# A change to a kernel

A Trainium2 kernel in Tile. Each change is traced through the code before it is run; then its result is given, and at the end why.

## The inputs

The reference program's inputs, by name, type and shape:

~~~text
x: float32 [2, 1024, 256]
cond_1024: float32 [2, 256]
L0_cond_Wx: float32 [256, 1024]
L0_cond_Wh: float32 [256, 1024]
L0_cond_b: float32 [1024]
L1_cond_W_router: float32 [8, 512]
L1_cond_router_bias: float32 [8]
L1_cond_s_w1: float32 [2, 512, 256]
L1_cond_s_w3: float32 [2, 512, 256]
L1_cond_s_w2: float32 [2, 256, 512]
L1_cond_r_w1: float32 [8, 256, 256]
L1_cond_r_w2: float32 [8, 256, 256]
~~~

## The kernel

This version passes the check below.

~~~python
from collections import deque
from contextlib import ExitStack
import concourse.bass as bass
import concourse.tile as tile
from concourse import mybir
from concourse.masks import make_identity
from concourse._compat import with_exitstack
F32 = mybir.dt.float32
BF16 = mybir.dt.bfloat16
AF = mybir.ActivationFunctionType
ALU = mybir.AluOpType
AX = mybir.AxisListType
PSUM = bass.MemoryType.PSUM
P = 128
N = 2
T = 1024
D = 256
K = D // P
Q = 4
ROWS = P // Q
TB = ROWS // N
E = 8
HR = 256
NS = 2
HS = 512
TOP_K = 2
GROUPS = [128] * 7 + [64] * 2
FILL_BANKS = 2
ROOM = 2
OUT_SCALE = 1.0 / (NS + TOP_K)
RSQRT2 = 0.7071067811865476
BLOCKS = [(0, 0, 0, 128), (0, 1, 0, 64), (1, 0, 0, 128), (0, 1, 64, 128), (1, 1, 0, 128)]
class Fill:
    def __init__(self):
        self.pe, self.act, self.dve = deque(), deque(), deque()
        self.step = 0
        self.banks = FILL_BANKS
    def add(self, queue, cost, fn, lag):
        queue.append((self.step + lag, cost, fn))
    def to_act(self, cost, fn, lag=0):
        self.add(self.act, cost, fn, lag)
    def to_dve(self, cost, fn, lag=1):
        self.add(self.dve, cost, fn, lag)
    def run(self, queue, budget):
        while queue and queue[0][0] <= self.step and queue[0][1] <= budget:
            _, cost, fn = queue.popleft()
            budget -= cost
            fn()
    def run_pe(self, count):
        done = 0
        while done < count and self.pe and self.pe[0][0] <= self.banks:
            opens, fn = self.pe.popleft()
            self.banks -= opens
            fn()
            done += 1
        return done
    def let_go(self):
        self.banks += 1
@with_exitstack
def lstm_moe_kernel(
    ctx: ExitStack,
    tc: tile.TileContext,
    xT: bass.AP,
    condT: bass.AP,
    wx: bass.AP,
    wh: bass.AP,
    b: bass.AP,
    wrT: bass.AP,
    rbias: bass.AP,
    s_w1T: bass.AP,
    s_w3T: bass.AP,
    s_w2T: bass.AP,
    r_w1T: bass.AP,
    r_w2T: bass.AP,
    out: bass.AP,
):
    nc = tc.nc
    const = ctx.enter_context(tc.tile_pool(name="const", bufs=1))
    wx_sb = const.tile([P, K, 4 * D], F32, name="wx_sb")
    wh_sb = const.tile([P, K, 4 * D], F32, name="wh_sb")
    cond_sb = const.tile([P, K, N], F32, name="cond_sb")
    xT_sb = const.tile([P, K, T, N], F32, name="xT_sb")
    b_sb = const.tile([P, 4 * D], F32, name="b_sb")
    one_sb = const.tile([P, ROWS], F32, name="one_sb")
    nc.vector.memset(b_sb, 0.0)
    nc.vector.memset(one_sb, 0.0)
    nc.vector.memset(one_sb[0:1, :], 1.0)
    xT_v = xT.rearrange("(k p) t n -> p k t n", p=P)
    nc.sync.dma_start(out=b_sb[0:1, :], in_=b)
    nc.sync.dma_start(out=cond_sb, in_=condT.rearrange("(k p) n -> p k n", p=P))
    for k in range(K):
        nc.sync.dma_start(out=wx_sb[:, k, :], in_=wx[k * P : (k + 1) * P, :])
        nc.scalar.dma_start(out=wh_sb[:, k, :], in_=wh[k * P : (k + 1) * P, :])
    for q in range(4):
        for k in range(K):
            cols = slice(q * T // 4, (q + 1) * T // 4)
            nc.sync.dma_start(out=xT_sb[:, k, cols, :], in_=xT_v[:, k, cols, :])
    wr_sb = const.tile([P, 2 * K, E], F32, name="wr_sb")
    rb_sb = const.tile([P, E], F32, name="rb_sb")
    w1_sb = const.tile([P, K, NS * HS], F32, name="w1_sb")
    w3_sb = const.tile([P, K, NS * HS], F32, name="w3_sb")
    w2_sb = const.tile([P, NS * HS // P, D], F32, name="w2_sb")
    r1_sb = const.tile([P, K, E * HR], F32, name="r1_sb")
    r2_sb = const.tile([P, E * HR // P, D], F32, name="r2_sb")
    nc.sync.dma_start(out=wr_sb, in_=wrT.rearrange("(k p) e -> p k e", p=P))
    nc.sync.dma_start(out=rb_sb, in_=rbias.to_broadcast([P, E]))
    nc.sync.dma_start(out=w1_sb, in_=s_w1T.rearrange("(k p) f -> p k f", p=P))
    nc.sync.dma_start(out=w3_sb, in_=s_w3T.rearrange("(k p) f -> p k f", p=P))
    nc.sync.dma_start(out=w2_sb, in_=s_w2T.rearrange("(c p) d -> p c d", p=P))
    nc.sync.dma_start(out=r1_sb, in_=r_w1T.rearrange("(k p) f -> p k f", p=P))
    nc.sync.dma_start(out=r2_sb, in_=r_w2T.rearrange("(c p) d -> p c d", p=P))
    SHARED = OUT_SCALE / NS
    ident = const.tile([P, P], F32, name="ident")
    make_identity(nc, ident)
    ident_s = const.tile([P, P], F32, name="ident_s")
    nc.vector.tensor_scalar(ident_s, ident, 1.0 / SHARED, None, ALU.mult)
    rev = const.tile([P, E], F32, name="rev")
    nc.gpsimd.iota(
        rev,
        pattern=[[-1, E]],
        base=E,
        channel_multiplier=0,
        allow_small_or_imprecise_dtypes=True,
    )
    x2T = const.tile([P, K, T, N], F32, name="x2T")
    gates_ps = ctx.enter_context(tc.tile_pool(name="gates_ps", bufs=2, space=PSUM))
    fill_ps = ctx.enter_context(tc.tile_pool(name="fill_ps", bufs=FILL_BANKS, space=PSUM))
    cells_ps = ctx.enter_context(tc.tile_pool(name="cells_ps", bufs=1, space=PSUM))
    stepp = ctx.enter_context(tc.tile_pool(name="step", bufs=3))
    stepsp = ctx.enter_context(tc.tile_pool(name="steps", bufs=2))
    hidden = ctx.enter_context(tc.tile_pool(name="hidden", bufs=1))
    work = ctx.enter_context(tc.tile_pool(name="work", bufs=3))
    route = ctx.enter_context(tc.tile_pool(name="route", bufs=2))
    fill = Fill()
    busy_x = const.tile([P, 2 * P], F32, name="busy_x")
    nc.vector.memset(busy_x, 0.0)
    cond_lg = const.tile([P, E], F32, name="cond_lg")
    x2 = x2T.rearrange("p k t n -> p k (t n)")
    out_tn = out.rearrange("n t d -> t n d")
    def condition_scores():
        cond_b = const.tile([P, K, P // N, N], F32, name="cond_b")
        nc.vector.tensor_copy(
            cond_b, cond_sb.unsqueeze(2).to_broadcast([P, K, P // N, N])
        )
        lg = fill_ps.tile([P, 2, 256], F32, name="ps_f")[:, :, :E]
        for k in range(K):
            nc.tensor.matmul(
                lg[:, 0, :], cond_b[:, k].rearrange("p s n -> p (s n)"), wr_sb[:, K + k, :],
                start=(k == 0), stop=(k == K - 1),
            )
        nc.vector.tensor_copy(cond_lg, lg[:, 0, :])
    def experts(t0, S):
        W = N * S
        NT = W // P
        mov = [x2[:, k, N * t0 : N * t0 + W] for k in range(K)]
        st = {}
        def lhs(k, i):
            return toks(mov[k], i)
        def toks(a, i):
            return a[:, i * P : (i + 1) * P]
        def scores(i):
            if i == 0:
                st["lg"] = fill_ps.tile([P, 2, 256], F32, name="ps_f")[:, :, :E]
            for k in range(K):
                nc.tensor.matmul(
                    st["lg"][:, i, :], lhs(k, i), wr_sb[:, k, :],
                    start=(k == 0), stop=(k == K - 1),
                )
            if i == NT - 1:
                fill.to_dve(0.2, add_condition)
        def big(name):
            return route.tile([P, NT, E], F32, name=name)
        def small(name):
            return route.tile([P, NT], F32, name=name)
        def wide(a):
            return a.unsqueeze(2).to_broadcast([P, NT, E])
        def add_condition():
            st["z"] = big("z")
            nc.vector.tensor_add(
                st["z"], st["lg"][:, :NT, :], cond_lg.unsqueeze(1).to_broadcast([P, NT, E])
            )
            fill.let_go()
            fill.to_act(0.25, squash, lag=1)
        def squash():
            st["s"] = big("s")
            nc.scalar.activation(st["s"], st["z"], AF.Sigmoid)
            for fn in choose():
                fill.to_dve(0.18, fn)
        def choose():
            s = st["s"]
            rev_w = rev.unsqueeze(1).to_broadcast([P, NT, E])
            ops = []
            sel0 = big("sel")
            ops.append(lambda: nc.vector.tensor_tensor(
                sel0, s, rb_sb.unsqueeze(1).to_broadcast([P, NT, E]), ALU.add))
            sel = sel0
            hots = []
            for j in range(TOP_K):
                m, eq, pos = small(f"m{j}"), big(f"eq{j}"), big(f"pos{j}")
                first, hot = small(f"first{j}"), big(f"hot{j}")
                ops.append(lambda m=m, sel=sel: nc.vector.tensor_reduce(m, sel, AX.X, ALU.max))
                ops.append(lambda eq=eq, sel=sel, m=m: nc.vector.tensor_tensor(
                    eq, sel, wide(m), ALU.is_equal))
                ops.append(lambda pos=pos, eq=eq: nc.vector.tensor_tensor(pos, eq, rev_w, ALU.mult))
                ops.append(lambda first=first, pos=pos: nc.vector.tensor_reduce(
                    first, pos, AX.X, ALU.max))
                ops.append(lambda hot=hot, pos=pos, first=first: nc.vector.tensor_tensor(
                    hot, pos, wide(first), ALU.is_equal))
                hots.append(hot)
                if j + 1 < TOP_K:
                    left = big(f"left{j}")
                    ops.append(lambda left=left, hot=hot, sel=sel: nc.vector.scalar_tensor_tensor(
                        left, hot, -3.0e38, sel, ALU.mult, ALU.add))
                    sel = left
            hot, picked = big("hot"), big("picked")
            den, ok, den_e, rec = small("den"), small("ok"), small("den_e"), small("rec")
            rec_ok, even = small("rec_ok"), small("even")
            scaled, evened, gate = big("scaled"), big("evened"), big("gate")
            st["gate"] = gate
            g = OUT_SCALE / 2
            ops += [
                lambda: nc.vector.tensor_add(hot, hots[0], hots[1]),
                lambda: nc.vector.tensor_mul(picked, hot, s),
                lambda: nc.vector.tensor_reduce(den, picked, AX.X, ALU.add),
                lambda: nc.vector.tensor_scalar(ok, den, 1e-9, None, ALU.is_gt),
                lambda: nc.vector.tensor_scalar(den_e, den, 1e-9, None, ALU.add),
                lambda: nc.vector.reciprocal(rec, den_e),
                lambda: nc.vector.scalar_tensor_tensor(rec_ok, rec, g, ok, ALU.mult, ALU.mult),
                lambda: nc.vector.tensor_scalar(
                    even, ok, -g / TOP_K, g / TOP_K, ALU.mult, ALU.add),
                lambda: nc.vector.tensor_tensor(scaled, picked, wide(rec_ok), ALU.mult),
                lambda: nc.vector.tensor_tensor(evened, hot, wide(even), ALU.mult),
                lambda: nc.vector.tensor_add(gate, scaled, evened),
            ]
            return ops
        def up_product(ps, half, w, c, k):
            nc.tensor.matmul(
                ps[:, half, :W], w[:, k, c * P : (c + 1) * P], mov[k],
                start=(k == 0), stop=(k == K - 1), skip_group_check=True,
            )
        def shared_up(c, i):
            if i == 0:
                if c == 0:
                    st["h_s"] = hidden.tile([P, NS * HS // P, N * P], F32, name="h_s")
                st["up"] = fill_ps.tile([P, 2, 256], F32, name="ps_f")
            up_product(st["up"], i // K, w3_sb if i // K else w1_sb, c, i % K)
            if i == 2 * K - 1:
                ps = st["up"]
                fill.to_act(0.4, lambda: shared_act(c, ps))
        def shared_act(c, ps):
            sg = work.tile([P, N * P], F32, name="sg")
            nc.scalar.activation(sg[:, :W], ps[:, 0, :W], AF.Sigmoid)
            y = work.tile([P, N * P], F32, name="y")
            fill.to_dve(0.4, lambda: nc.vector.tensor_mul(y[:, :W], ps[:, 0, :W], sg[:, :W]))
            fill.to_dve(0.4, lambda: shared_gate(c, ps, y))
        def shared_gate(c, ps, y):
            nc.vector.tensor_mul(st["h_s"][:, c, :W], ps[:, 1, :W], y[:, :W])
            fill.let_go()
        def routed_up(c2, i):
            if i == 0:
                if c2 == 0:
                    st["h_r"] = hidden.tile([P, E * HR // P, N * P], F32, name="h_r")
                st["up"] = fill_ps.tile([P, 2, 256], F32, name="ps_f")
            up_product(st["up"], i // K, r1_sb, 2 * c2 + i // K, i % K)
            if i == 2 * K - 1:
                ps = st["up"]
                fill.to_act(0.65, lambda: routed_act(c2, ps))
        def routed_act(c2, ps):
            er = work.tile([P, 2, N * P], F32, name="er")
            nc.scalar.activation(er[:, :, :W], ps[:, :, :W], AF.Erf, scale=RSQRT2)
            for half in range(2):
                fill.to_dve(0.45, lambda half=half: routed_gate(c2, half, ps, er))
        def routed_gate(c2, half, ps, er):
            nc.vector.scalar_tensor_tensor(
                st["h_r"][:, 2 * c2 + half, :W], er[:, half, :W], 1.0, ps[:, half, :W],
                ALU.add, ALU.mult,
            )
            if half:
                fill.let_go()
        def shared_down(i, c):
            if c < 0:
                st["down"] = fill_ps.tile([P, 2, 256], F32, name="ps_f")
                x_kqj = st["down"][:, 0, :].rearrange("p (q k j) -> p k q j", q=Q, k=K)
                for k in range(K):
                    nc.tensor.matmul(
                        x_kqj[:, k], lhs(k, i), ident_s,
                        start=(k == 0), stop=False, skip_group_check=True,
                    )
                return
            last = c == NS * HS // P - 1
            nc.tensor.matmul(
                st["down"][:, 0, :], toks(st["h_s"][:, c, :], i), w2_sb[:, c, :],
                start=False, stop=last, skip_group_check=True,
            )
            if last:
                ps = st["down"]
                fill.to_dve(0.45, lambda: begin_sum(i, ps))
        def begin_sum(i, ps):
            st["acc", i] = work.tile([P, D], F32, name="acc")
            nc.vector.tensor_scalar(st["acc", i], ps[:, 0, :], SHARED, None, ALU.mult)
            fill.let_go()
        def routed_down(i, e2, j):
            if j == 0:
                st["down"] = fill_ps.tile([P, 2, 256], F32, name="ps_f")
            ps, half, h = st["down"], j // (HR // P), j % (HR // P)
            c = (2 * e2 + half) * (HR // P) + h
            nc.tensor.matmul(
                ps[:, half, :], toks(st["h_r"][:, c, :], i), r2_sb[:, c, :],
                start=(h == 0), stop=(h == HR // P - 1), skip_group_check=True,
            )
            if j == 2 * (HR // P) - 1:
                for half in range(2):
                    fill.to_dve(0.5, lambda half=half: add_expert(i, 2 * e2 + half, ps[:, half, :]))
        def add_expert(i, e, ps):
            acc = st["acc", i]
            nc.vector.scalar_tensor_tensor(
                acc, ps, st["gate"][:, i, e : e + 1], acc, ALU.mult, ALU.add
            )
            if e % 2:
                fill.let_go()
            if e == E - 1:
                t = t0 + i * (P // N)
                nc.sync.dma_start(out=out_tn[t : t + P // N], in_=acc)
        units = [(int(i == 0), lambda i=i: scores(i)) for i in range(NT)]
        for c in range(NS * HS // P):
            units += [(int(i == 0), lambda c=c, i=i: shared_up(c, i)) for i in range(2 * K)]
        for c2 in range(E * HR // P // 2):
            units += [(int(i == 0), lambda c2=c2, i=i: routed_up(c2, i)) for i in range(2 * K)]
        for i in range(NT):
            units += [
                (int(c < 0), lambda i=i, c=c: shared_down(i, c))
                for c in range(-1, NS * HS // P)
            ]
            for e2 in range(E // 2):
                units += [
                    (int(j == 0), lambda i=i, e2=e2, j=j: routed_down(i, e2, j))
                    for j in range(2 * (HR // P))
                ]
        fill.pe.extend(units)
    SLOT = K * ROWS
    DIAG = SLOT + N
    hs, diags = [], []
    for i in range(2):
        flat = const.tile([P, TB * DIAG], F32, name=f"h{i}")
        nc.gpsimd.memset(flat, 0.0)
        hs.append(flat[:, : TB * SLOT].rearrange("p (u k r) -> p u k r", k=K, r=ROWS))
        diags.append(flat.rearrange("p (u s) -> p u s", s=DIAG)[:, :, :SLOT])
    def h_at(t):
        return hs[t // TB % 2][:, t % TB]
    def h_cols(t):
        u = t % TB
        return h_at(t)[:, :, N * u : N * (u + 1)]
    def project(ps, grp, k):
        for m in range(K):
            for q in range(Q):
                cols = slice(q * D + m * P, q * D + (m + 1) * P)
                nc.tensor.matmul(
                    ps[m][q * ROWS : (q + 1) * ROWS],
                    one_sb if k < 0 else xT_sb[:, k, grp * TB : (grp + 1) * TB, :],
                    b_sb[:, cols] if k < 0 else wx_sb[:, k, cols],
                    start=(k < 0),
                    stop=False,
                    skip_group_check=True,
                )
    def gates_tile():
        tiles = [gates_ps.tile([P, 4, P], F32, name=f"ps{m}") for m in range(K)]
        return [a[:, 0] for a in tiles], [a[:, 1] for a in tiles], tiles[0][:, 2:]
    def residual(grp, u0, u1):
        t0 = grp * TB - 1
        nc.gpsimd.tensor_add(
            x2T[:, :, t0 + u0 : t0 + u1, :],
            xT_sb[:, :, t0 + u0 : t0 + u1, :],
            diags[grp % 2][:, u0:u1].rearrange("p u (k r) -> p k u r", r=ROWS)[:, :, :, :N],
        )
    ends, e0 = {}, 0
    for S in GROUPS:
        ends[e0 + S - 1] = (e0, S)
        e0 += S
    assert e0 == T
    nc.vector.tensor_copy(h_cols(0), cond_sb)
    zero = const.tile([P, TB, K, N], F32, name="zero")
    nc.vector.memset(zero, 0.0)
    def results():
        flat = stepsp.tile([P, TB, K, 9 * N], F32, name="results")
        sgm = flat[:, :, :, : 6 * N].rearrange("p u m (a n z) -> p u m a n z", n=N, z=2)
        gf = flat[:, :, :, 6 * N : 8 * N].rearrange("p u m (n z) -> p u m n z", z=2)
        for m in range(K):
            nc.scalar.activation(sgm[:, :, m, 0, :, 0], zero[:, :, m], AF.Copy)
        return sgm, gf, flat[:, :, :, 8 * N :]
    nxt_results = results()
    cells = [cells_ps.tile([P, 2, N, 2], F32, name=f"c{m}") for m in range(K)]
    c_prev = [cells[m][:, 1] for m in range(K)]
    for m in range(K):
        nc.vector.memset(cells[m], 0.0)
    nxt, nxt_turned, _ = gates_tile()
    for k in range(-1, K):
        project(nxt, 0, k)
    condition_scores()
    due = 0
    for t in range(T):
        fill.step = t
        grp, u = divmod(t, TB)
        if u == 0:
            ps, turned = nxt, nxt_turned
            nxt, nxt_turned, busy = gates_tile()
            sgm, gf, tnh = nxt_results
        for k, m, c0, c1 in BLOCKS:
            for q in range(Q):
                nc.tensor.matmul(
                    ps[m][q * ROWS : (q + 1) * ROWS][:, c0:c1],
                    h_at(t)[:, k, :],
                    wh_sb[:, k, q * D + m * P + c0 : q * D + m * P + c1],
                    start=False,
                    stop=(u == TB - 1 and k == K - 1),
                    skip_group_check=True,
                )
        ahead = t + TB < T and u in (1, 6, 11)
        if ahead:
            project(nxt, grp + 1, u // 5 - 1)
        left = max(1, due - t)
        done = fill.run_pe(-(-len(fill.pe) // left))
        for _ in range(ROOM - done - ahead):
            nc.tensor.matmul(
                busy.rearrange("p a j -> p (a j)"), busy_x[:, :P], busy_x,
                start=(u == 0), stop=False, skip_group_check=True,
            )
        rows = slice(N * u, N * (u + 1))
        gT = [turned[m].rearrange("p (a r) -> p a r", r=ROWS) for m in range(K)]
        c_new = [cells[m][:, t % 2] for m in range(K)]
        seen = [stepp.tile([P, N], F32, name=f"seen{m}") for m in range(K)]
        def transpose(m):
            nc.vector.transpose(turned[m], ps[m])
        def squash(m):
            nc.scalar.activation(sgm[:, u, m, :, :, 1], gT[m][:, 0:3, rows], AF.Sigmoid)
            nc.scalar.activation(gf[:, u, m, :, 0], gT[m][:, 3, rows], AF.Tanh)
        def forget(m):
            nc.vector.tensor_mul(gf[:, u, m, :, 1], sgm[:, u, m, 1, :, 1], c_prev[m][:, :, 1])
        def cell(m):
            nc.vector.tensor_copy(seen[m], gf[:, u, m, :, 0])
            nc.vector.tensor_tensor_scan(
                c_new[m].rearrange("p n z -> p (n z)"),
                sgm[:, u, m, 0].rearrange("p n z -> p (n z)"),
                gf[:, u, m].rearrange("p n z -> p (n z)"),
                0.0, ALU.mult, ALU.add,
            )
        def squash_cell(m):
            nc.scalar.activation(tnh[:, u, m], c_new[m][:, :, 1], AF.Tanh)
        def output(m):
            nc.vector.tensor_mul(h_cols(t + 1)[:, m], sgm[:, u, m, 2, :, 1], tnh[:, u, m])
        for fn in (transpose, squash):
            for m in range(K):
                fn(m)
        for m in range(K):
            forget(m)
            cell(m)
            squash_cell(m)
        for m in range(K):
            output(m)
        if u == TB // 2 and t + TB < T:
            nxt_results = results()
        else:
            fill.run(fill.act, 1.0)
        c_prev = c_new
        if u == TB - 1:
            residual(grp, int(grp == 0 or t - TB in ends), TB)
        if t in ends:
            residual(grp + 1, 0, 1)
            if t == T - 1:
                drain(fill)
            t0, S = ends[t]
            experts(t0, S)
            due = t + S
        if u == TB // 2 and t > TB:
            met = stepp.tile([P, 1], F32, name="met")
            nc.vector.tensor_copy(met, x2T[:, 0, t - u - 2, :1])
        fill.run(fill.dve, 0.5)
    drain(fill)
def drain(fill):
    while fill.pe or fill.act or fill.dve:
        fill.step += 1
        fill.run_pe(4)
        fill.run(fill.act, 100.0)
        fill.run(fill.dve, 100.0)
def kernel(
    x,
    cond_1024,
    L0_cond_Wx,
    L0_cond_Wh,
    L0_cond_b,
    L1_cond_W_router,
    L1_cond_router_bias,
    L1_cond_s_w1,
    L1_cond_s_w3,
    L1_cond_s_w2,
    L1_cond_r_w1,
    L1_cond_r_w2,
):
    import numpy as np
    import concourse.bacc as bacc
    from concourse.bass_utils import run_bass_kernel_spmd
    def units(w):
        w = np.asarray(w)
        return w.reshape(Q, K, ROWS, -1).swapaxes(0, 1).reshape(w.shape)
    def gates(w):
        w = np.asarray(w)
        return w.reshape(-1, 4, Q, K, ROWS).transpose(0, 2, 3, 1, 4).reshape(w.shape)
    def up(w):
        return units(np.asarray(w).transpose(2, 0, 1).reshape(D, -1))
    def down(w):
        return np.asarray(w).transpose(0, 2, 1).reshape(-1, D)
    wr = np.asarray(L1_cond_W_router).T
    ins = {
        "xT": units(np.asarray(x).transpose(2, 1, 0)),
        "condT": units(np.asarray(cond_1024).T),
        "wx": gates(units(L0_cond_Wx)),
        "wh": gates(units(L0_cond_Wh)),
        "b": gates(np.asarray(L0_cond_b).reshape(1, -1)),
        "wrT": np.concatenate([units(wr[:D]), units(wr[D:])]),
        "rbias": np.asarray(L1_cond_router_bias).reshape(1, -1),
        "s_w1T": up(L1_cond_s_w1),
        "s_w3T": up(L1_cond_s_w3),
        "s_w2T": down(L1_cond_s_w2),
        "r_w1T": up(L1_cond_r_w1),
        "r_w2T": down(L1_cond_r_w2),
    }
    nc = bacc.Bacc("TRN2", target_bir_lowering=False, num_devices=1)
    arrays, args = {}, []
    for name, a in ins.items():
        a = np.ascontiguousarray(a)
        arrays[f"in_{name}_dram"] = a
        args.append(
            nc.dram_tensor(
                f"in_{name}_dram", a.shape, mybir.dt.from_np(a.dtype), kind="ExternalInput"
            ).ap()
        )
    args.append(nc.dram_tensor("out_dram", (N, T, D), F32, kind="ExternalOutput").ap())
    with tile.TileContext(nc) as tc:
        with tc.manual_schedule():
            lstm_moe_kernel(tc, *args)
    r = run_bass_kernel_spmd(nc, [arrays], core_ids=[0])
    return r.results[0]["out_dram"]
~~~

## The check

Each version is built for the chip and then run in the instruction-level simulator with its race detector on. The run must end, and the outputs must be finite and agree with the reference within bounds. A version can fail by a data race, a semaphore race, a deadlock, NaN or inf, wrong values, a read of memory that it has not written, or a refusal by the build. The simulator fills memory that was never written with NaN and refuses most reads of bytes that still belong to an earlier tile. Tile gives a tile its slot at its first write; tiles of one tag take their slots in the order in which the code first writes them, while other ready work may be reordered; a deadlock over slots is found when the kernel is built.

## Change 1, to the kernel above

~~~diff
--- before.py
+++ after.py
@@ -33,6 +33,8 @@
 class Fill:
     def __init__(self):
         self.pe, self.act, self.dve = deque(), deque(), deque()
+        self.aside = deque()
+        self.last = False
         self.step = 0
         self.banks = FILL_BANKS
     def add(self, queue, cost, fn, lag):
@@ -41,6 +43,14 @@
         self.add(self.act, cost, fn, lag)
     def to_dve(self, cost, fn, lag=1):
         self.add(self.dve, cost, fn, lag)
+    def to_aside(self, cost, fn):
+        if self.last:
+            self.aside.append(fn)
+        else:
+            self.to_dve(cost, fn)
+    def run_aside(self, count):
+        for _ in range(min(count, len(self.aside))):
+            self.aside.popleft()()
     def run(self, queue, budget):
         while queue and queue[0][0] <= self.step and queue[0][1] <= budget:
             _, cost, fn = queue.popleft()
@@ -86,14 +96,17 @@
     nc.vector.memset(one_sb, 0.0)
     nc.vector.memset(one_sb[0:1, :], 1.0)
     xT_v = xT.rearrange("(k p) t n -> p k t n", p=P)
+    FIRST = 16
     nc.sync.dma_start(out=b_sb[0:1, :], in_=b)
+    for k in range(K):
+        nc.scalar.dma_start(out=wx_sb[:, k, :], in_=wx[k * P : (k + 1) * P, :])
+        nc.sync.dma_start(out=xT_sb[:, k, :FIRST, :], in_=xT_v[:, k, :FIRST, :])
     nc.sync.dma_start(out=cond_sb, in_=condT.rearrange("(k p) n -> p k n", p=P))
     for k in range(K):
-        nc.sync.dma_start(out=wx_sb[:, k, :], in_=wx[k * P : (k + 1) * P, :])
-        nc.scalar.dma_start(out=wh_sb[:, k, :], in_=wh[k * P : (k + 1) * P, :])
+        nc.sync.dma_start(out=wh_sb[:, k, :], in_=wh[k * P : (k + 1) * P, :])
     for q in range(4):
         for k in range(K):
-            cols = slice(q * T // 4, (q + 1) * T // 4)
+            cols = slice(max(FIRST, q * T // 4), (q + 1) * T // 4)
             nc.sync.dma_start(out=xT_sb[:, k, cols, :], in_=xT_v[:, k, cols, :])
     wr_sb = const.tile([P, 2 * K, E], F32, name="wr_sb")
     rb_sb = const.tile([P, E], F32, name="rb_sb")
@@ -132,6 +145,14 @@
     work = ctx.enter_context(tc.tile_pool(name="work", bufs=3))
     route = ctx.enter_context(tc.tile_pool(name="route", bufs=2))
     fill = Fill()
+    def bank():
+        if fill.last:
+            pool, name = behind[0]
+            behind.rotate(-1)
+        else:
+            pool, name = fill_ps, "ps_f"
+        return pool.tile([P, 2, 256], F32, name=name)
+    behind = deque([(gates_ps, "ps0"), (fill_ps, "ps_f"), (gates_ps, "ps1")])
     busy_x = const.tile([P, 2 * P], F32, name="busy_x")
     nc.vector.memset(busy_x, 0.0)
     cond_lg = const.tile([P, E], F32, name="cond_lg")
@@ -142,7 +163,7 @@
         nc.vector.tensor_copy(
             cond_b, cond_sb.unsqueeze(2).to_broadcast([P, K, P // N, N])
         )
-        lg = fill_ps.tile([P, 2, 256], F32, name="ps_f")[:, :, :E]
+        lg = bank()[:, :, :E]
         for k in range(K):
             nc.tensor.matmul(
                 lg[:, 0, :], cond_b[:, k].rearrange("p s n -> p (s n)"), wr_sb[:, K + k, :],
@@ -154,13 +175,14 @@
         NT = W // P
         mov = [x2[:, k, N * t0 : N * t0 + W] for k in range(K)]
         st = {}
+        piece = 0.4 if W > P else 0.25
         def lhs(k, i):
             return toks(mov[k], i)
         def toks(a, i):
             return a[:, i * P : (i + 1) * P]
         def scores(i):
             if i == 0:
-                st["lg"] = fill_ps.tile([P, 2, 256], F32, name="ps_f")[:, :, :E]
+                st["lg"] = bank()[:, :, :E]
             for k in range(K):
                 nc.tensor.matmul(
                     st["lg"][:, i, :], lhs(k, i), wr_sb[:, k, :],
@@ -185,7 +207,7 @@
             st["s"] = big("s")
             nc.scalar.activation(st["s"], st["z"], AF.Sigmoid)
             for fn in choose():
-                fill.to_dve(0.18, fn)
+                fill.to_aside(0.18, fn)
         def choose():
             s = st["s"]
             rev_w = rev.unsqueeze(1).to_broadcast([P, NT, E])
@@ -234,15 +256,17 @@
             ]
             return ops
         def up_product(ps, half, w, c, k):
-            nc.tensor.matmul(
-                ps[:, half, :W], w[:, k, c * P : (c + 1) * P], mov[k],
-                start=(k == 0), stop=(k == K - 1), skip_group_check=True,
-            )
+            rows = P if W > P else ROWS
+            for r in range(0, P, rows):
+                nc.tensor.matmul(
+                    ps[r : r + rows, half, :W], w[:, k, c * P + r : c * P + r + rows], mov[k],
+                    start=(k == 0), stop=(k == K - 1), skip_group_check=True,
+                )
         def shared_up(c, i):
             if i == 0:
                 if c == 0:
                     st["h_s"] = hidden.tile([P, NS * HS // P, N * P], F32, name="h_s")
-                st["up"] = fill_ps.tile([P, 2, 256], F32, name="ps_f")
+                st["up"] = bank()
             up_product(st["up"], i // K, w3_sb if i // K else w1_sb, c, i % K)
             if i == 2 * K - 1:
                 ps = st["up"]
@@ -251,8 +275,8 @@
             sg = work.tile([P, N * P], F32, name="sg")
             nc.scalar.activation(sg[:, :W], ps[:, 0, :W], AF.Sigmoid)
             y = work.tile([P, N * P], F32, name="y")
-            fill.to_dve(0.4, lambda: nc.vector.tensor_mul(y[:, :W], ps[:, 0, :W], sg[:, :W]))
-            fill.to_dve(0.4, lambda: shared_gate(c, ps, y))
+            fill.to_dve(piece, lambda: nc.vector.tensor_mul(y[:, :W], ps[:, 0, :W], sg[:, :W]))
+            fill.to_dve(piece, lambda: shared_gate(c, ps, y))
         def shared_gate(c, ps, y):
             nc.vector.tensor_mul(st["h_s"][:, c, :W], ps[:, 1, :W], y[:, :W])
             fill.let_go()
@@ -260,7 +284,7 @@
             if i == 0:
                 if c2 == 0:
                     st["h_r"] = hidden.tile([P, E * HR // P, N * P], F32, name="h_r")
-                st["up"] = fill_ps.tile([P, 2, 256], F32, name="ps_f")
+                st["up"] = bank()
             up_product(st["up"], i // K, r1_sb, 2 * c2 + i // K, i % K)
             if i == 2 * K - 1:
                 ps = st["up"]
@@ -269,7 +293,7 @@
             er = work.tile([P, 2, N * P], F32, name="er")
             nc.scalar.activation(er[:, :, :W], ps[:, :, :W], AF.Erf, scale=RSQRT2)
             for half in range(2):
-                fill.to_dve(0.45, lambda half=half: routed_gate(c2, half, ps, er))
+                fill.to_dve(piece, lambda half=half: routed_gate(c2, half, ps, er))
         def routed_gate(c2, half, ps, er):
             nc.vector.scalar_tensor_tensor(
                 st["h_r"][:, 2 * c2 + half, :W], er[:, half, :W], 1.0, ps[:, half, :W],
@@ -279,7 +303,7 @@
                 fill.let_go()
         def shared_down(i, c):
             if c < 0:
-                st["down"] = fill_ps.tile([P, 2, 256], F32, name="ps_f")
+                st["down"] = bank()
                 x_kqj = st["down"][:, 0, :].rearrange("p (q k j) -> p k q j", q=Q, k=K)
                 for k in range(K):
                     nc.tensor.matmul(
@@ -301,7 +325,7 @@
             fill.let_go()
         def routed_down(i, e2, j):
             if j == 0:
-                st["down"] = fill_ps.tile([P, 2, 256], F32, name="ps_f")
+                st["down"] = bank()
             ps, half, h = st["down"], j // (HR // P), j % (HR // P)
             c = (2 * e2 + half) * (HR // P) + h
             nc.tensor.matmul(
@@ -312,6 +336,7 @@
                 for half in range(2):
                     fill.to_dve(0.5, lambda half=half: add_expert(i, 2 * e2 + half, ps[:, half, :]))
         def add_expert(i, e, ps):
+            fill.run_aside(len(fill.aside))
             acc = st["acc", i]
             nc.vector.scalar_tensor_tensor(
                 acc, ps, st["gate"][:, i, e : e + 1], acc, ALU.mult, ALU.add
@@ -395,7 +420,6 @@
     nxt, nxt_turned, _ = gates_tile()
     for k in range(-1, K):
         project(nxt, 0, k)
-    condition_scores()
     due = 0
     for t in range(T):
         fill.step = t
@@ -463,13 +487,17 @@
         c_prev = c_new
         if u == TB - 1:
             residual(grp, int(grp == 0 or t - TB in ends), TB)
+        if t == 32:
+            condition_scores()
         if t in ends:
             residual(grp + 1, 0, 1)
             if t == T - 1:
                 drain(fill)
+                fill.last = True
+                fill.banks += 4
             t0, S = ends[t]
             experts(t0, S)
-            due = t + S
+            due = t + S - 8
         if u == TB // 2 and t > TB:
             met = stepp.tile([P, 1], F32, name="met")
             nc.vector.tensor_copy(met, x2T[:, 0, t - u - 2, :1])
@@ -481,6 +509,7 @@
         fill.run_pe(4)
         fill.run(fill.act, 100.0)
         fill.run(fill.dve, 100.0)
+        fill.run_aside(3)
 def kernel(
     x,
     cond_1024,
~~~

### Trace

1. Hunks in order.
- `Fill` gains `aside`, `last`, `to_aside` and `run_aside`.
- Loads: `wx` moves to the scalar queue, `wh` to sync, and `xT` steps 0..15 come first.
- `bank()` and `behind`: in the last group, expert banks rotate over tags `ps0`, `ps_f`, `ps1`.
- `piece` is a smaller cost estimate when W = 128.
- `choose()` ops go to `to_aside`.
- `up_product` splits its output into four 32-row pieces when W = 128.
- `add_expert` first empties `aside`.
- `condition_scores()` moves to t = 32.
- At T-1, `fill.last = True` and `fill.banks += 4`.
- `due` is 8 steps earlier.
- `drain` runs three aside ops per trip.

2. Loads. Are all bytes of `xT_sb` still written? `FIRST` = 16. q = 0 loads columns 16..255, and q = 1..3 load 256..511, 512..767 and 768..1023, since `max(16, 256)` changes nothing. Columns 0..15 come from the new line. `project(nxt, 0, k)` reads `grp * TB : (grp + 1) * TB` = 0..15, exactly that first piece. Both k halves of `wx` and `wh` are still loaded. Tile places the waits from the tile accesses, so the change of queue leaves the order to semaphores. It closes.

3. `condition_scores()` at t = 32. Who reads `cond_lg` first? `add_condition`, queued only after `experts`, whose first call is at t = 127. At t = 32 `fill.pe` is empty, so the uncounted `ps_f` bank is free; its copy into `cond_lg` follows at once. `fill.last` is False, so the tag is `ps_f`. `wr_sb` and `cond_sb` are written by DMA in the code above. It closes.

4. `up_product` at W = 128. `rows = P if W > P else ROWS` gives 32. Outputs are `ps[r : r + 32, half, :128]` for r = 0, 32, 64, 96, with stationary `[128, 32]` and moving `[128, 128]`: legal column tiles. Does a `start` destroy a neighbour? The Trainium skill's PSUM page says `first_mm` clears bits over the bank in the written quadrants only. Half 0 runs k = 0 for all r, then k = 1 for all r; each k = 1 finds its own quadrant's bits set and adds. Half 1 starts only after half 0 is complete (`i // K`), and clearing leaves data. All four use the full contraction rows, so there are no different row tiles. The sum is whole.

5. Last group: number of banks. `drain(fill)` returns all banks, so `fill.banks` is 2, then 6. Tags `ps0`, `ps_f`, `ps1` have two buffers each, six banks of `[P, 2, 256]` F32 = 2 KiB, equal to the gates tile's `[P, 4, P]`. Are the gates tiles finished? At T-1 the `nc.vector.transpose(turned[m], ps[m])` and every `busy` matmul stand earlier in the code, and no later line touches them. The last `nxt` `ps1` tile is never written, so it never takes a slot. The slots can be released.

6. Does the fixed rotation ever choose a tag with both tiles held while the total count says free? S = 64: W = 128, NT = 1. Units: 1 score, 32 shared, 32 routed, 9 shared down, 16 routed down. `drain` runs four per trip.
- Trip 1: `scores(0)` takes tile 0 (`ps0`); `shared_up(0, 0..2)` takes tile 1 (`ps_f`).
- Trip 2: `shared_up(0, 3)`, then tile 2 (`ps1`); `shared_act(0)`; `add_condition` frees tile 0.
- Trip 3: tile 3 (`ps0`); `squash` fills `aside`; both DVE ops of c = 0 free tile 1.
- Middle trip n: tile n opens; tiles n-1 and n-2 are held; tile n-3, the last of its tag, was freed in trip n-1.
- Trip 17: units 64..67: `routed_up(7, 3)`, then `shared_down` opens tile 17. Tile 14 is free.
- Trip 19: shared down ends; tile 18 opens. Tile 16 was freed in trip 18.
- Trip 20: tile 19 opens; `begin_sum` frees tile 17. Trip 21: tile 20, tag of 17. Trip 22: tile 21, tag of 18, freed in trip 21.
No tag ever has both tiles held at an opening, so there is no slot cycle.

7. Does the wider bank allowance let a down product read `h_s` or `h_r` before it is written? `shared_gate(7)` runs in trip 10; `shared_down` reads from trip 17. `routed_act(7)` is in trip 17 and its two gates in trip 18; `routed_down` first reads in trip 19. Writes precede reads in the code.

8. Aside ops. `choose()` gives 12 selection ops plus 11, hence 23, and `popleft` keeps their order. Three per trip from trip 3 takes eight trips. The first `add_expert` is in trip 21, and `fill.run_aside(len(fill.aside))` would finish any rest before `st["gate"]` is read. `drain` does not test `aside`, but `add_expert` closes that. `acc` is made in trip 20 by `begin_sum`, ahead in the FIFO.

9. `due` and `piece` in the loop. With two banks, can a burst at `left = 1` read an unwritten `h_r`? If `routed_up(7)` and `shared_down` hold both banks, `routed_down` cannot open. When `begin_sum` frees one, `e2 = 0` reads chunks 0..3, long written; `e2 = 1` needs a further release, which stands in the DVE queue behind the gates of chunks 14, 15. Those gates precede `e2 = 3`. `sg`, `y` and `er` stay at two or so in flight with three buffers.

10. `busy` in the final group of steps, t = 1008..1023. `start=(u == 0)` needs a busy matmul at t = 1008, and no `project` follows there to clear bits. The earlier `due` and smaller `piece` may make `done` four at t = 1008, so that later busy matmuls add zeros onto whatever the slot held, in a region nobody reads. Is that a fault? The operands are finite and the columns `tiles[0][:, 2:]` have no reader, so no value can change; tile 0 of step 6 starts with `start=True` and clears the bank. Whether the simulator treats an accumulation over an earlier tile's set bits as a refused read cannot be settled from the printed lines, nor can the exact `done` at that step. It remains a small open risk; the old pacing also gave uneven `done` counts there.

11. Weighing: slot order, written order, flags and loads all close. The riskiest new access is the expert bank in gates tags, closed by `behind.rotate(-1)` with the trip count in step 6. The remaining doubt is step 10. The forecast is that the version passes.

Verdict before the run: it passes the check (chance of passing: 77 in 100).

### Result

The version read memory that it had not written, or went out of bounds.

~~~text
RuntimeError: Attempt to read data for psum tensor ps0_43832 (id: 331) accessed memory that's potentially conflicting with
  - ps0_42240 (line 391, id: 313)
~~~

## Trying a fix

Step 10 found it. `ps0_43832` is likely the `nxt` tile made at t = 1008, and `ps0_42240` the slot's earlier owner. With `done` at 2 there, no busy matmul has `start=True`; later ones accumulate. The last group needs its own start; elsewhere `project` clears first.

~~~diff
--- before.py
+++ after.py
@@ -447,5 +447,5 @@
             nc.tensor.matmul(
                 busy.rearrange("p a j -> p (a j)"), busy_x[:, :P], busy_x,
-                start=(u == 0), stop=False, skip_group_check=True,
+                start=(u == 0 or t + TB >= T), stop=False, skip_group_check=True,
             )
         rows = slice(N * u, N * (u + 1))
~~~

In steps 1008 to 1023 every busy matmul now overwrites its columns, so none reads the slot's old bytes. No `project` writes that bank then, so clearing its bits harms no sum. Earlier groups keep their flags, and `project(nxt, grp + 1, -1)` clears before any later busy matmul. No tile or bank is added. The risk left is a second fault in the final drain, where expert tiles take gates tags. Chance of passing: 88 in 100.

The patched version passed the check.

The run confirms that the missing `start` of the busy matmuls in the last group was the fault. Nothing was run on a chip. In the last group each busy matmul now overwrites, with no order added and nothing of the change given up. The patch only quiets the check: without it the busy matmuls add zeros to columns that nobody reads, so no output value changes. The cause's "With `done` at 2 there" is false: at t = 1008, 53 units and `left` 7 ask for eight, and the one free bank lets four run. That leaves no room for a busy matmul, so its `start` is still not issued there.

## Why change 1 failed

The deciding rule, in the Trainium skill's PSUM page, is that a matmul without `first_mm` adds where the bit is set. After the `project` start at t = 977, bank stalls from t = 980 on let busy matmuls set the slot's bits again. The late ones at t = 1018 add there. Before the change, a bank stall at t = 1008 let the start be issued. On a chip only zeros are added to columns that nobody reads, so only the checker objects (not run).

The trace in hindsight. Step 10 reached the place, then dismissed it: "Whether the simulator treats an accumulation over an earlier tile's set bits as a refused read cannot be settled". The check as stated refuses most reads of an earlier tile's bytes, and accumulation where the bit is set needs the old value. Unread columns settle the values only, not that refusal.

It also left `done` at t = 1008 as not to be settled, although the printed costs, lags and banks settle it. Its "four" was right: that drops the start, and the bank stall at t = 1018 brings the later matmuls. Its remark that "the old pacing also gave uneven `done` counts" protects nothing. With `due` at 1023 and the old costs the same count gives 73 units and no free bank at t = 1008, so `done` is 0 and the start is issued. The patched version no longer depends on that stall.

The slot count of step 6 recounts correctly.

To carry over. When a change alters the pacing of filler work, check for each new PSUM tile that a `start` tied to a fixed loop index, or another matmul's `start` that clears the bank, still comes before the first matmul without one. The last group needs the most care, since the other matmul's `start` may be absent there.
